# A change to a kernel

A Trainium2 kernel in raw Bass. Each change is traced through the code before it is run; then its result is given, and at the end why.

## The inputs

From the reference program:

~~~python
kernel_name = 'mk_gnn_preln_d1_gnn_r8_573406'
_drawn_inputs = setup_inputs
def setup_inputs(seed: int=0):
    np.random.seed(seed)
    _w = jnp.asarray
    def _rec_inputs():
        import jax
        import jax.numpy as jnp
        _gk = jax.random.key(seed)
        x = -0.000202 + 1 * jax.random.normal(jax.random.fold_in(_gk, 1), (6250, 128), jnp.float32)
        src = jax.random.randint(jax.random.fold_in(_gk, 2), (200000,), 0, 6250, jnp.int32)
        dst = jnp.minimum((6250 * jax.random.uniform(jax.random.fold_in(_gk, 3), (200000,)) ** 2.0).astype(jnp.int32), 49999)
        _o = jnp.argsort(dst, stable=True)
        src = src[_o]
        dst = dst[_o]
        edge_attr_128 = -5.16925e-05 + 1.00005 * jax.random.normal(jax.random.fold_in(_gk, 12), (200000, 128), jnp.float32)
        return (x, src, dst, edge_attr_128)
    x, src, dst, edge_attr_128 = _rec_inputs()
    def _L0_gnn_setup():
        import jax, jax.numpy as jnp
        import numpy as np
        C = 128
        N_NODES = 6250
        N_EDGES = 100000
        BN_EPS = 1e-05
        def batchnorm(h, w, b):
            mu = jnp.mean(h, axis=0)
            var = jnp.mean((h - mu) ** 2, axis=0)
            return (h - mu) * jax.lax.rsqrt(var + BN_EPS) * w + b
        key = jax.random.key(seed)
        ks = jax.random.split(key, 10)
        lim1 = 1.0 / np.sqrt(2 * C)
        lim2 = 1.0 / np.sqrt(2 * C)
        return {'x': jax.random.normal(ks[0], (N_NODES, C), dtype=jnp.float32), 'edge_index': jax.random.randint(ks[1], (2, N_EDGES), 0, N_NODES), 'edge_attr': jax.random.normal(ks[2], (N_EDGES, C), dtype=jnp.float32), 'u': jax.random.normal(ks[3], (256, C), dtype=jnp.float32), 'batch': jax.random.randint(ks[4], (N_NODES,), 0, 256), 'w1': jax.random.uniform(ks[5], (C, 2 * C), jnp.float32, -lim1, lim1), 'b1': jax.random.uniform(ks[6], (C,), jnp.float32, -lim1, lim1), 'bn1_w': jnp.ones((C,), jnp.float32), 'bn1_b': jnp.zeros((C,), jnp.float32), 'w2': jax.random.uniform(ks[7], (C, 2 * C), jnp.float32, -lim2, lim2), 'b2': jax.random.uniform(ks[8], (C,), jnp.float32, -lim2, lim2), 'bn2_w': jnp.ones((C,), jnp.float32), 'bn2_b': jnp.zeros((C,), jnp.float32)}
    _L0_gnn_all = _L0_gnn_setup()
    _L0_gnn_in = {k: v for k, v in _L0_gnn_all.items() if k in ('u', 'w1', 'b1', 'bn1_w', 'bn1_b', 'w2', 'b2', 'bn2_w', 'bn2_b')}
    del _L0_gnn_all
    return {'x': x, 'src': src, 'dst': dst, 'edge_attr_128': edge_attr_128, 'L0_gnn_u': _L0_gnn_in['u'], 'L0_gnn_w1': _L0_gnn_in['w1'], 'L0_gnn_b1': _L0_gnn_in['b1'], 'L0_gnn_bn1_w': _L0_gnn_in['bn1_w'], 'L0_gnn_bn1_b': _L0_gnn_in['bn1_b'], 'L0_gnn_w2': _L0_gnn_in['w2'], 'L0_gnn_b2': _L0_gnn_in['b2'], 'L0_gnn_bn2_w': _L0_gnn_in['bn2_w'], 'L0_gnn_bn2_b': _L0_gnn_in['bn2_b']}
def setup_inputs(seed=0):
    import zlib
    import numpy as np
    out = dict(_drawn_inputs(seed))
    spreads = {'L0_gnn_bn1_w': (1.0, 0.586),
     'L0_gnn_bn1_b': (0.0, 0.8),
     'L0_gnn_bn2_w': (1.0, 0.2),
     'L0_gnn_bn2_b': (0.0, 0.1)}
    factors = {'L0_gnn_b1': 8.0, 'L0_gnn_b2': 8.0}
    for name, (base, spread) in spreads.items():
        noise = np.random.default_rng([zlib.crc32(name.encode()), seed]).standard_normal(out[name].shape)
        drawn = base * np.exp(spread * noise) if base else spread * noise
        out[name] = jnp.asarray(drawn.astype(out[name].dtype))
    for name, factor in factors.items():
        out[name] = (out[name] * factor).astype(out[name].dtype)
    return out
~~~

## The kernel

This version passes the check below. Parts that the changes do not touch are left out, as marked.

~~~python
from contextlib import ExitStack
import concourse.bass as bass
from concourse import mybir
F32 = mybir.dt.float32
F32R = mybir.dt.float32r
BF16 = mybir.dt.bfloat16
I16 = mybir.dt.int16
I32 = mybir.dt.int32
U32 = mybir.dt.uint32
ALU = mybir.AluOpType
ACT = mybir.ActivationFunctionType
AX_X = mybir.AxisListType.X
ds = bass.ds
P = 128
K = 4
GE = P * K
U = 12
H = 3
CU = U // H
EB = 6
NPS = 3
PU = U // 2
WIN = 48
HALF = 64
BANK = 512
LN_EPS = 1e-5
# ... lines 27 to 34 stand in the diff
    if isinstance(value, int) and value <= 0:
        return
    eng.wait_ge(sem, value)
# ... lines 38 to 41 left out
def gnn_kernel(nc, x, src, dst, edge_attr, w1, b1, bn1_w, bn1_b, w2, b2, bn2_w, bn2_b, out):
    N, C = x.shape
    E = edge_attr.shape[0]
    assert C == P
    NT = -(-N // P)
    NP = NT * P
    N_LAST = N - (NT - 1) * P
    LTURNS = NT // LT
    assert LTURNS * LT == NT
    FULL = E // GE
# ... lines 52 to 54 left out
    LOOPED = TURNS * U
    TAIL_ROWS = (E - FULL * GE) // K
    assert 0 < TAIL_ROWS < P and FULL * GE + TAIL_ROWS * K == E
    GROUPS = FULL + 1
# ... lines 59 to 61 left out
    SPLIT_STEPS = 2 * LTURNS
    PICKED = range(SPLIT_STEPS + GAP, LOOPED, GAP)
    REGULAR = GROUPS - len(PICKED)
    assert FULL not in PICKED and PICKED[-1] < LOOPED
    X_TILES = 2
    X_TURNS = (NT - 1) // X_TILES
    assert X_TURNS * X_TILES == NT - 1 and 1 + X_TURNS < TURNS
    def picked_to(n):
# ... lines 70 to 75 stand in the diff
    ROW_CHUNKS = 8
    ROW_BATCH = P // (2 * ROW_CHUNKS)
    ROW_K = K - 1
    BY_ROWS = [next(n for n in range((f + 1) * ROW_CHUNKS * H + 8, GROUPS) if n not in PICKED)
               for f in range(FULL // H // ROW_CHUNKS - 1)]
    assert BY_ROWS[-1] < LOOPED
    def rows_of(n):
        return P if n < FULL else TAIL_ROWS
    CHUNKS = FULL // H
    SWIN = BANK
    NWIN = -(-N // SWIN)
    TABLE = max(NWIN * SWIN, N + WIN)
    PARTS = TURNS - 1
    COLS = -(-N // PARTS)
    assert PARTS <= P and PARTS * COLS <= TABLE and 2 * COLS <= GROUPS * K
# ... lines 91 to 94 left out
    assert TURNS3 * U3 == CHF and TURNS3 >= 3
    CH_TAIL = N - CHF * CH
    assert CH_TAIL <= P
    p_dram = nc.dram_tensor("p_table", [NP, C], F32, kind="Internal").ap()
# ... lines 99 to 104 stand in the diff
            return ctx.enter_context(nc.sbuf_tensor(name, shape, dt))
        def sb_over(name, base, shape, dt):
            return nc.alloc_sbuf_tensor_at(name, shape, dt, offset=base)
        def next_base():
            return -(-nc.sbuf_base // 32) * 32
        def sem(name):
            return ctx.enter_context(nc.semaphore(name))
        ps = ctx.enter_context(nc.psum_tensor("ps", [P, 8, BANK], F32))
        ident = sb("ident", [P, P])
        ones_bf = sb("ones_bf", [P, P], BF16)
# ... lines 115 to 120 left out
        src_all = w_all[:, :, :].rearrange("p a b -> p (a b)").bitcast(I32)
        wT = sb("wT", [P, 4, C])
        vecs = sb("vecs", [P, 6])
        x_base = next_base()
        x_sb = sb("x_sb", [P, NT, C])
        hT = sb("hT", [P, NP])
        agg_base = next_base()
        agg = sb("agg", [P, 2, TABLE])
        agg_flat = agg[:, :, :].rearrange("p a n -> p (a n)")
# ... lines 130 to 141 stand in the diff
        IB = BLK * GE
        assert 5 * IB <= 2 * TABLE
        raw = [agg_flat[:, i * IB:(i + 1) * IB] for i in range(5)]
# ... lines 145 to 147 left out
        dmin = sb("dmin", [P, BLK])
        dmax = sb("dmax", [P, BLK])
        dspan = sb("dspan", [P, BLK])
        dspan1 = sb("dspan1", [P, 1])
        span_all = sb("span_all", [1, 1])
        base_i = sb("base_i", [P, BLK], I32)
        edge_buf = sb("edge_buf", [P, 2 * EB + U + 4, GE])
        e_buf = edge_buf[:, 0:EB, :]
        z_buf = edge_buf[:, EB:2 * EB, :]
        g_buf = edge_buf[:, 2 * EB:2 * EB + U, :]
        t_buf = edge_buf[:, 2 * EB + U:, :]
        zi_buf = edge_buf[:, 0:U, :]
        f_buf = g_buf[:, 0:6, :]
        m_buf = g_buf[:, 6:12, :]
        hot_bf = sb("hot_bf", [P, NPS, K, WIN], BF16)
        hot_base = next_base()
# ... lines 164 to 172 stand in the diff
        bias_1 = sb("bias_1", [P, 2])
        minus_w = sb("minus_w", [P, 2])
        src_space = src_idx[:, :, :].rearrange("p g k -> p (g k)").bitcast(F32)
        cnt_part, inv_part = [src_space[0:PARTS, i * COLS:(i + 1) * COLS] for i in range(2)]
        bn_mv = sb("bn_mv", [P, 2])
        bn_k = sb("bn_k", [P, 5])
        stats2 = sb("stats2", [P, CHF + 1, 6])
        bn2_mv = sb("bn2_mv", [P, 2])
        bn2_k = sb("bn2_k", [P, 5])
# ... lines 182 to 224 left out
        g_in = [sem(f"g_in{s}") for s in range(U)]
        row_idx_in = [sem(f"row_idx_in{b}") for b in range(2)]
        rows_in = [sem(f"rows_in{b}") for b in range(2)]
        e_turned = sem("e_turned")
# ... lines 229 to 235 stand in the diff
        high_masked = sem("high_masked")
# ... lines 237 to 247 stand in the diff
        cnt_hot = sem("cnt_hot")
        cnt_ready = sem("cnt_ready")
        cnt_added = sem("cnt_added")
# ... lines 251 to 291 left out
        e_full = edge_attr[0:FULL * GE, :].rearrange("(g p k) c -> p g (k c)", p=P, k=K)
        e_tail = edge_attr[FULL * GE:E, :].rearrange("(p k) c -> p (k c)", k=K)
        out_full = out[0:CHF * CH, :].rearrange("(n t p) c -> p n t c", p=P, t=CH // P)
        def count(it, s):
            return it * U + s
# ... lines 297 to 306 stand in the diff
        turn_bank = [ps[:, U3 + b, :] for b in range(U3)]
        def edge_turns(eng, turn):
            turn(0, U)
            with eng.Fori(1, TURNS) as it:
                turn(it, U)
            turn(TURNS, SHORT)
        def scale_tiles(eng, it, tiles, scale):
            eng.wait_ge(ln_ready, it + 1)
            wait(eng, x_turned, it - 1)
# ... lines 316 to 318 left out
        def load_indices(eng, raw_idx, ids, landed):
            b0 = (BLK - 1) * P * GE
            eng.dma_start(raw_idx[:, 0:BLK - 1, :], ids[0:b0].rearrange("(j g e) -> g j e", g=P, e=GE)).then_inc(landed, 16)
            eng.dma_start(raw_idx[0:B_ROWS, BLK - 1, :], ids[b0:FULL * GE].rearrange("(g e) -> g e", e=GE)).then_inc(landed, 16)
            eng.dma_start(raw_idx[B_ROWS:B_ROWS + 1, BLK - 1, 0:TAIL_E],
                          ids[FULL * GE:E].rearrange("(g e) -> g e", g=1)).then_inc(landed, 16)
            eng.dma_start(raw_idx[B_ROWS:B_ROWS + 1, BLK - 1, TAIL_E:GE],
                          ids[FULL * GE:FULL * GE + GE - TAIL_E].rearrange("(g e) -> g e", g=1)).then_inc(landed, 16)
# ... lines 327 to 335 left out
        def _(sp):
# ... lines 337 to 350 left out
            for it in range(LTURNS):
                sp.wait_ge(p_kept, it + 1)
                sp.dma_start(p_view[:, it, :, :], x_sb[:, it * LT:(it + 1) * LT, :]).then_inc(p_out, 16)
            sp.wait_ge(x_turned, LTURNS)
            def load_edges(c):
                half = c % 2
# ... lines 357 to 363 stand in the diff
                z_complete(c * H + H)
                sp.dma_start(z_dram[c, :, :], z_buf[:, half * H:(half + 1) * H, :].rearrange("p a b -> p (a b)")).then_inc(z_out[half], 16)
            def load_bases():
# ... lines 367 to 370 left out
            def load_sources(j):
                n = PICKED[j]
                wait(sp, src_ready, j)
                sp.dma_start(src_all, src[n * GE:(n + 1) * GE].partition_broadcast(P)).then_inc(src_row_in, 16)
            row_src = src[0:FULL * GE].rearrange("(g p k) -> g k p", p=P, k=K)
            def load_row_indices(f):
                sp.dma_start(row_idx[:, f % 2, :], row_src[BY_ROWS[f]:BY_ROWS[f] + 1, ROW_K, :],
                             allow_slow_non_contiguous=True).then_inc(row_idx_in[f % 2], 16)
            def fetch_rows(c, half):
                f, part = divmod(c - 2, ROW_CHUNKS)
                if not 0 <= f < len(BY_ROWS):
                    return
                first = (part * 2 + half) * ROW_BATCH
                if first == 0:
# ... lines 385 to 391 stand in the diff
                for i, node in enumerate(nodes):
                    p = first + i
                    sp.dma_start(win_rows[p:p + 1, f % 2, :], p_dram[ds(node, 1), :]).then_inc(rows_in[f % 2], 16)
                if part == ROW_CHUNKS - 1 and half == 1 and f + 2 < len(BY_ROWS):
# ... lines 396 to 398 left out
            for c in range(CHUNKS):
                load_edges(c)
                fetch_rows(c, 0)
                if c == 1:
# ... lines 403 to 408 stand in the diff
                if c >= 2:
                    store_z(c - 2)
                fetch_rows(c, 1)
            sp.wait_ge(e_turned, FULL - H)
            sp.dma_start(e_buf[0:TAIL_ROWS, 0, :], e_tail).then_inc(e_in[0], 16)
            store_z(CHUNKS - 2)
            def store_rest():
                store_z(CHUNKS - 1)
                z_complete(GROUPS)
                sp.dma_start(z_dram[CHUNKS, :, 0:TAIL_E], z_buf[:, 0, 0:TAIL_E]).then_inc(z_out[0], 16)
# ... lines 419 to 421 left out
            def load_z(it, c):
                if isinstance(it, int) and it == 0 and c == 0:
                    sp.wait_ge(e_turned, GROUPS)
                    for landed in z_out:
                        sp.wait_ge(landed, 16 * U)
                if isinstance(it, int) and it == 0 and c == 2:
                    store_rest()
                    all_z_stored()
                    sp.wait_ge(z_counted, GROUPS)
                wait(sp, lin_ready, (it - 1) * PU + -(-(c * H + H) // 2))
                sp.dma_start(zi_buf[:, c * H:(c + 1) * H, :].rearrange("p a b -> p (a b)"),
                             z_dram[ds(it * CU + c, 1), :, :].rearrange("n p f -> (n p) f")).then_inc(z_in[c], 16)
            def invert_counts():
                sp.dma_start(cnt_dram.rearrange("(o n) -> o n", o=1), agg[0:1, 1, 0:PARTS * COLS]).then_inc(cnt_out, 16)
# ... lines 436 to 439 left out
            def take_inverse(n):
                sp.dma_start(agg[:, 1, ds(n * COLS, COLS)], inv_dram[ds(n * COLS, COLS)].partition_broadcast(P)).then_inc(inv_in, 16)
            def turn_c(it, groups):
# ... lines 443 to 447 left out
                if isinstance(it, int) and it == 0:
                    sp.wait_ge(cnt_added, GROUPS + 1)
# ... lines 450 to 456 left out
            with sp.If(wide < WIN):
                turn_c(0, U)
                sp.wait_ge(q_ready, PICKED[-1] + 1)
                with sp.Fori(1, 1 + X_TURNS) as it:
                    turn_c(it, U)
                    load_x_again((it - 1) * X_TILES, X_TILES)
                load_x_end()
                with sp.Fori(1 + X_TURNS, TURNS) as it:
                    turn_c(it, U)
                turn_c(TURNS, SHORT)
                sp.wait_ge(lin_ready, (TURNS - 1) * PU + -(-(SHORT + 1) // 2))
                sp.dma_start(zi_buf[:, SHORT, 0:TAIL_E], z_dram[CHUNKS, :, 0:TAIL_E]).then_inc(z_in[SHORT // H], 16)
            with sp.Else():
                sp.wait_ge(q_ready, PICKED[-1] + 1)
# ... lines 471 to 476 stand in the diff
                with sp.Fori(0, CHUNKS) as n:
                    for s in range(H):
                        sp.wait_ge(slow_elu, n * H + s + 1)
                        sp.dma_start(e_buf[:, 0, :], z_dram[ds(n, 1), :, s * GE:(s + 1) * GE].rearrange("n p f -> (n p) f")).then_inc(slow_in, 16)
                sp.wait_ge(slow_elu, FULL + 1)
                sp.dma_start(e_buf[:, 0, 0:TAIL_E], z_dram[CHUNKS, :, 0:TAIL_E]).then_inc(slow_in, 16)
                sp.wait_ge(slow_added, GROUPS * NWIN + 1)
# ... lines 484 to 487 left out
            def store_res(it, s):
                wait(sp, res_ready, it * U3 + s + 1)
                sp.dma_start(out_full[:, ds(it * U3 + s, 1), :, :].rearrange("p n t c -> p (n t) c"),
                             res_buf[:, s, :].rearrange("p (t c) -> p t c", c=C)).then_inc(res_out[s], 16)
# ... lines 492 to 495 left out
            sp.dma_start(out[CHF * CH:N, :], res_buf[0:CH_TAIL, 0, 0:C]).then_inc(res_out[0], 16)
# ... lines 497 to 500 left out
        def _(pool):
            pool.memset(src_raw[:, BLK - 1, :], 0).then_inc(idx_cleared, 1)
            pool.memset(dst_raw[:, BLK - 1, :], 0).then_inc(idx_cleared, 1)
            pool.memset(x_sb[:, NT - 1, :], 0.0).then_inc(x_cleared, 1)
            pool.memset(ident[:, :], 0.0).then_inc(ident_zero, 1)
# ... lines 506 to 516 left out
            for i in range(LTURNS):
                tiles = slice(i * LT, (i + 1) * LT)
                pool.wait_ge(ln_step, (i + 1) * LT)
                pool.tensor_tensor(rstd[:, tiles], ln_mv[:, tiles, 1], ln_eps[:, :], ALU.add).then_inc(ln_root, 1)
# ... lines 521 to 526 left out
            def gather(n):
                r = regular_to(n)
                rows = rows_of(n)
                for k in range(ROW_K if n in BY_ROWS else K):
# ... lines 531 to 534 left out
                    ).then_inc(g_in[r % U], 16)
            pool.wait_ge(idx_kept, 1)
            pool.wait_ge(p_out, 16 * LTURNS)
            for n in range(GROUPS):
                if n in PICKED:
                    continue
                r = regular_to(n)
# ... lines 542 to 548 stand in the diff
            pool.wait_ge(bn_step, 2)
            pool.tensor_tensor(bn_k[:, 0:1], bn_k[:, 0:1], minus_half[:, 0:1], ALU.pow).then_inc(bn_step, 1)
            def line(it, q, groups, cols):
                m = it * PU + q
                for c in sorted({2 * q // H, (2 * q + groups - 1) // H}):
                    pool.wait_ge(z_in[c], 16 * (it + 1))
                wait(pool, lin_turned, m - NPS + 1)
            def line_now(it, q, groups, cols):
                f = q % NPS * 2
                pool.tensor_scalar(f_buf[:, f:f + 2, :].rearrange("p a b -> p (a b)")[:, 0:cols],
                                   zi_buf[:, 2 * q:2 * q + 2, :].rearrange("p a b -> p (a b)")[:, 0:cols],
                                   bn_k[:, 1:2], bn_k[:, 4:5], ALU.mult, ALU.add).then_inc(lin_ready, 1)
            def turn_c(it, groups):
                for q in range(groups // 2):
                    after, slot = norm(it, q + 2, PU)
                    following = (after, slot, 2, 2 * GE)
# ... lines 565 to 567 left out
                    if not ends:
                        line(*following)
                        line_now(*following)
            pool.wait_ge(flag_ready, 1)
# ... lines 572 to 578 stand in the diff
                for it in range(TURNS):
                    turn_c(it, U)
                turn_c(TURNS, SHORT)
                pool.wait_ge(win_added, GROUPS)
            with pool.Else():
                pool.wait_ge(slow_added, GROUPS * NWIN + 1)
            pool.wait_ge(inv_in, 16 * PARTS)
            def ratio(it, s, cols):
                n = it * U3 + s
                cs = ds(n * CH, cols)
                wait(pool, mean_ready, n - U3 + 1)
                pool.tensor_tensor(ratio_buf[:, s, 0:cols], agg[:, 0, cs], agg[:, 1, cs], ALU.mult).then_inc(ratio_ready, 1)
            node_chunks(pool, ratio)
            pool.wait_ge(bn_step, 7)
            pool.tensor_scalar(bn2_k[:, 0:1], bn2_mv[:, 1:2], BN_EPS, None, ALU.add).then_inc(bn_step, 1)
# ... lines 594 to 596 left out
        def _(pe):
            pe.wait_ge(consts_ready, 7)
            pe.wait_ge(w_in, 32)
            for i, w in enumerate((w1_sb, w2_sb)):
                for j in range(2):
                    last = pe.transpose(ps[:, 6, (2 * i + j) * C:(2 * i + j + 1) * C], w[:, j * C:(j + 1) * C], ident[:, :])
            last.then_inc(w_turned, 1)
            def turn_indices(what, ready, value, first):
                pe.wait_ge(ready, value)
                for n in range(first, first + BLK):
                    if n >= 2:
                        pe.wait_ge(idx_kept, n - 1)
                    for k in range(K):
                        last = pe.transpose(ps[:, 7 - n % 2, k * P:(k + 1) * P], what[:, n - first, k:GE:K], ident[:, :])
                    last.then_inc(idx_turned, 1)
            pe.wait_ge(wT_ready, 2)
            def turn_x(it):
# ... lines 614 to 616 left out
                for t in range(LT):
                    last = pe.transpose(tr_bank[it % 2][:, t * P:(t + 1) * P], x_st[it % 2][:, t * P:(t + 1) * P], ident[:, :])
                last.then_inc(x_turned, 1)
            def table(it):
                pe.wait_ge(hT_kept, it + 1)
                wait(pe, p_kept, it - 1)
                for t in range(LT):
                    tile = it * LT + t
                    last = pe.matmul(p_bank[it % 2][:, t * P:(t + 1) * P], hT[:, tile * P:(tile + 1) * P], wT[:, 0, :], start=True, stop=True)
                last.then_inc(p_product, 1)
# ... lines 627 to 631 left out
            pe.wait_ge(p_kept, LTURNS - 1)
# ... lines 633 to 637 left out
            pe.transpose(ps[0:1, 6, 0:P], dspan1[:, 0:1], ident[:, :]).then_inc(span_turned, 1)
            pe.wait_ge(p_kept, LTURNS)
            pe.wait_ge(flag_ready, 1)
            def turn_edges(n):
                rows = rows_of(n)
                if n % H == 0:
                    pe.wait_ge(e_in[n // H % 2], 16 * (n // EB + 1))
                wait(pe, eT_ready, n - EDGE_BANKS + 1)
                for k in range(K):
                    last = pe.transpose(edge_bank[n % EDGE_BANKS][:, k * rows:(k + 1) * rows],
                                        e_buf[0:rows, n % EB, k * C:(k + 1) * C], ident[0:rows, 0:rows])
                last.then_inc(e_turned, 1)
            def product(n):
                edges = K * rows_of(n)
                pe.wait_ge(eT_ready, n + 1)
# ... lines 653 to 666 stand in the diff
                for k in range(K):
# ... lines 668 to 675 stand in the diff
                pe.wait_ge(node_hot_ready, order + 1)
                if order == 0:
                    pe.wait_ge(low_ready, LTURNS)
                    pe.wait_ge(high_ready, LTURNS)
                pe.matmul(pick_bank, p_high[:, a, :], node_hot[order % RING], start=(a == 0), stop=False)
                last = pe.matmul(pick_bank, p_low[:, a, :], node_hot[order % RING], start=False, stop=False)
                last.then_inc(node_hot_used, 1)
            def window_counts(n):
                rows = rows_of(n)
                pe.wait_ge(cnt_hot, n + 1)
                wait(pe, cnt_added, n + 1)
                for k in range(K):
                    last = pe.matmul(cnt_bank, ones_bf[0:rows, :], hot_bf[0:rows, n % NPS, k, :],
                                     start=(k == 0), stop=(k == K - 1))
                last.then_inc(cnt_ready, 1)
            turn_edges(0)
            for n in range(GROUPS):
                if n + 1 < GROUPS:
                    turn_edges(n + 1)
                for block_now in blocks_of(n):
                    pick_rows(*block_now)
# ... lines 697 to 704 stand in the diff
            def turn_lines(it, q, groups, rows):
                m = it * PU + q
                f = q % NPS * 2
                pe.wait_ge(lin_ready, m + 1)
                wait(pe, elu_ready, m - 2 + 1)
                for g in range(groups):
                    for k in range(K):
                        last = pe.transpose(pair_bank[q % 2][0:rows, g, k * C:(k + 1) * C],
                                            f_buf[:, f + g, k * rows:(k + 1) * rows], ident[:, :])
                last.then_inc(lin_turned, 1)
            def windows(it, q, groups, rows):
# ... lines 716 to 718 left out
                wait(pe, rows_copied, m)
                for k in range(K):
                    for g in range(groups):
                        last = pe.matmul(ps[g * HALF:(g + 1) * HALF, 4, 0:C], one_hot[0:rows, q % NPS, g, k, :],
                                         m_buf[0:rows, q % NPS * 2 + g, k * C:(k + 1) * C],
                                         start=(k == 0), stop=(k == K - 1), tile_position=(0, g * HALF))
                last.then_inc(win_ready, 1)
            def turn_windows(it, q, groups):
# ... lines 727 to 729 left out
                wait(pe, win_added, 2 * (m - 1))
                pe.transpose(ps[:, 6 + q % 2, 0:used], win_rows[0:used, q % 2, :], ident[0:used, 0:used]).then_inc(win_turned, 1)
            def turn_c(it, groups):
                for q in range(groups // 2):
                    turn_lines(it, q, 2, P)
                    before, slot = norm(it, q - 2, PU)
                    if exists(before):
                        windows(before, slot, 2, P)
                    before, slot = norm(it, q - 3, PU)
# ... lines 739 to 752 left out
            with pe.Else():
                def slow_group(n, rows):
                    pe.wait_ge(slow_elu, n + 2)
                    for k in range(K):
                        last = pe.transpose(edge_bank[0][0:rows, k * C:(k + 1) * C],
                                            z_buf[:, 0, k * rows:(k + 1) * rows], ident[:, :])
                    last.then_inc(slow_turned, 1)
                    with pe.Fori(0, NWIN) as w:
# ... lines 761 to 768 left out
                        for k in range(K):
                            last = pe.matmul(win_bank[1][:, :], ones_bf[0:rows, :], hot[:, k, :].bitcast(BF16)[:, 1:2 * SWIN:2],
# ... lines 771 to 782 left out
            def turn_nodes(it, s, cols):
# ... lines 784 to 786 left out
                for t in range(-(-cols // P)):
                    rows = min(P, cols - t * P)
                    last = pe.transpose(turn_bank[s][0:rows, t * C:(t + 1) * C], node_buf[:, s, t * P:t * P + rows], ident[:, :])
# ... lines 790 to 793 left out
        def _(act):
            act.dma_start(w1_sb, w1).then_inc(w_in, 16)
            act.dma_start(w2_sb, w2).then_inc(w_in, 16)
            def keep_indices(kept, first):
                for n in range(first, first + BLK):
# ... lines 799 to 801 left out
                    act.activation(kept[:, j * P:j * P + size, :].rearrange("p g k -> p k g"),
                                   ps[:, 7 - n % 2, :].rearrange("p (k g) -> p k g", k=K)[:, :, 0:size], ACT.Copy).then_inc(idx_kept, 1)
# ... lines 804 to 808 left out
            def keep_table(it):
                act.wait_ge(p_product, it + 1)
                act.activation(x_sb[:, it * LT:(it + 1) * LT, :].rearrange("p t c -> p (t c)"), p_bank[it % 2], ACT.Copy).then_inc(p_kept, 1)
# ... lines 812 to 821 left out
            keep_indices(abs_dst, 2 * BLK)
            def keep_eT(n):
                edges = K * rows_of(n)
                act.wait_ge(e_turned, n + 1)
                wait(act, q_ready, n - NPS + 1)
                act.activation(t_buf[:, n % NPS, 0:edges], edge_bank[n % EDGE_BANKS][:, 0:edges], ACT.Copy).then_inc(eT_ready, 1)
            def keep_z(n):
                edges = K * rows_of(n)
                act.wait_ge(q_ready, n + 1)
# ... lines 831 to 843 stand in the diff
                act.activation(p_high[:, i * LT:(i + 1) * LT, :].rearrange("p t c -> p (t c)"), high_now[:, :], ACT.Copy).then_inc(high_ready, 1)
            act.wait_ge(vec_in, 16 * 6)
            keep_eT(0)
            for n in range(GROUPS):
                if n + 1 < GROUPS:
                    keep_eT(n + 1)
                keep_z(n)
# ... lines 851 to 857 stand in the diff
                act.wait_ge(lin_turned, m + 1)
                wait(act, win_ready, m - NPS + 1)
                f = q % NPS * 2
                b = q % 2 * 2
                act.activation(m_buf[0:rows, f:f + groups, :], ps[0:rows, b:b + groups, :], ACT.Exp,
                               bias=minus_one[0:rows, 0:1]).then_inc(exp_ready, 1)
            def copy_rows(it, q, groups):
# ... lines 865 to 867 left out
                wait(act, win_turned, m - 2 + 1)
                act.activation(win_rows[0:used, q % 2, :], ps[0:used, 4, 0:C], ACT.Copy).then_inc(rows_copied, 1)
            def turn_c(it, groups):
                for q in range(groups // 2):
                    exponent(it, q, 2, P)
                    before, slot = norm(it, q - 2, PU)
# ... lines 874 to 911 left out
        def _(dve):
# ... lines 913 to 950 left out
            dve.tensor_reduce(span_all[:, :], ps[0:1, 6, 0:P], AX_X, ALU.max).then_inc(span_step, 1)
# ... lines 952 to 954 left out
            dve.memset(agg[:, 1, :], 0.0).then_inc(cnt_added, 1)
            dve.wait_ge(base_in, 16)
            def statistics(n):
# ... lines 958 to 981 stand in the diff
                dve.tensor_scalar(high_now[:, :].bitcast(I32), chunk.bitcast(I32), HIGH_BITS, None, ALU.bitwise_and).then_inc(high_masked, 1)
                dve.wait_ge(high_masked, i + 1)
                dve.tensor_tensor(p_low[:, i * LT:(i + 1) * LT, :].rearrange("p t c -> p (t c)"), chunk, high_now[:, :],
                                  ALU.subtract).then_inc(low_ready, 1)
            def clear_one_hot():
                dve.wait_ge(node_hot_used, len(PICKED) * NT)
                dve.memset(one_hot[:, :, :, :, :].rearrange("p n g k w -> p (n g k w)"), 0.0).then_inc(hot_cleared, 1)
            def clear_sums(part):
                size = TABLE // 4
                dve.wait_ge(node_hot_used, len(PICKED) * NT)
                dve.memset(agg[:, 0, part * size:(part + 1) * size], 0.0).then_inc(sums_cleared, 1)
            def gather_looped():
                dve.wait_ge(z_counted, LOOPED)
                dve.memset(late_stats[:, 0:1], float(LOOPED * GE)).then_inc(late_step, 1)
                dve.bn_aggr(late_stats[:, 1:3], stats[:, :, :].rearrange("p n f -> p (n f)")).then_inc(late_step, 1)
                dve.wait_ge(late_step, 2)
                dve.tensor_scalar(late_stats[:, 2:3], late_stats[:, 2:3], float(LOOPED * GE), None, ALU.mult).then_inc(late_step, 1)
# ... lines 999 to 1004 left out
            def count_hot(n):
                rows = rows_of(n)
                wait(dve, cnt_ready, n - NPS + 1)
                hot(hot_bf[0:rows, n % NPS, :, :], n, 1, rows, iota[:, 0:WIN]).then_inc(cnt_hot, 1)
            def add_counts(n):
# ... lines 1010 to 1012 left out
                table = agg[:, 1, ds(base, WIN)]
                dve.tensor_tensor(table, table, cnt_bank, ALU.add).then_inc(cnt_added, 1)
            count_hot(0)
            for n in range(GROUPS + 1):
                if n > 0:
# ... lines 1018 to 1025 stand in the diff
                    statistics(n - 1)
                if n < SPLIT_STEPS and n % 2 == 0:
                    split_low(n // 2)
# ... lines 1029 to 1034 left out
            def bn_scale(mv, k, weight, minus_weight, shift, first):
# ... lines 1036 to 1039 left out
                dve.scalar_tensor_tensor(out=k[:, 4:5], in0=mv[:, 0:1], scalar=k[:, 2:3], in1=shift,
                                         op0=ALU.mult, op1=ALU.add).then_inc(bn_step, 1)
            dve.tensor_scalar(bias_1[:, 0:1], vecs[:, 1:2], 1.0, None, ALU.add).then_inc(late_step, 1)
            dve.tensor_scalar(bias_1[:, 1:2], vecs[:, 4:5], 1.0, None, ALU.add).then_inc(late_step, 1)
# ... lines 1044 to 1046 left out
            dve.wait_ge(z_counted, GROUPS)
# ... lines 1048 to 1051 left out
            def elu(it, q, groups, rows):
# ... lines 1053 to 1055 left out
                edges = m_buf[0:rows, f:f + groups, :]
# ... lines 1057 to 1078 left out
            LAG_C = 3
            def turn_c(it, groups):
                for q in range(groups // 2):
# ... lines 1082 to 1084 left out
                    before, slot = norm(it, q - LAG_C, PU)
# ... lines 1086 to 1096 left out
            with dve.If(wide < WIN):
# ... lines 1098 to 1102 left out
                for q in range(SHORT // 2 - LAG_C, SHORT // 2):
                    for g in range(2):
                        add_window(*norm(TURNS, q, PU), g)
# ... lines 1106 to 1111 stand in the diff
                dve.memset(agg[:, 1, :], 0.0).then_inc(slow_added, 1)
                dve.wait_ge(slow_added, 1)
                def slow_group(n, rows):
                    line = z_buf[:, 0, 0:K * rows]
# ... lines 1116 to 1118 left out
                    dve.tensor_scalar(line, e_buf[:, 0, 0:K * rows], bn_k[:, 1:2], bn_k[:, 4:5], ALU.mult, ALU.add).then_inc(slow_lin, 1)
# ... lines 1120 to 1123 left out
                    dve.tensor_copy(now, abs_dst[:, ds(n, 1), :].rearrange("p n k -> p (n k)")).then_inc(slow_dst, 1)
                    with dve.Fori(0, NWIN) as w:
# ... lines 1126 to 1128 left out
                        for k in range(K):
                            last = dve.tensor_scalar(z_buf[:, 2 + k, :], iota[:, :], now[:, k:k + 1], None, ALU.is_equal)
                        last.then_inc(slow_hot, 1)
# ... lines 1132 to 1135 left out
                        dve.tensor_tensor(table, table, ps[:, 6:8, :], ALU.add).then_inc(slow_added, 1)
# ... lines 1137 to 1151 left out
            def node_elu(it, s, cols):
                n = it * U3 + s
                line = node_buf[:, s, 0:cols]
# ... lines 1155 to 1167 left out
            LAG = 2
            for first, second in ((mean, node_statistics), (node_elu, residual)):
                if second is residual:
                    dve.wait_ge(x_again, 16 * (X_TURNS + 1))
                def turn_nodes(it, chunks, cols):
                    for s in range(chunks):
                        first(it, s, cols)
                        before, slot = norm(it, s - LAG, U3)
# ... lines 1176 to 1209 left out
~~~

## The check

Each version is built for the chip and then run in the instruction-level simulator with its race detector on. The run must end, and the outputs must be finite and agree with the reference within bounds. A version can fail by a data race, a semaphore race, a deadlock, NaN or inf, wrong values, a read of memory that it has not written, or a refusal by the build. The simulator fills memory that was never written with NaN and refuses most reads of bytes that still belong to an earlier tile.

## Change 1, to the kernel above

~~~diff
--- before.py
+++ after.py
@@ -27,8 +27,8 @@
 BN_EPS = 1e-5
 LT = 7
 ACT_TILES = 3
-GAP = 10
-RING = 5
+GAP = 11
+RING = 8
 HIGH_BITS = -4096
 EDGE_BANKS = 2
 def wait(eng, sem, value):
@@ -70,6 +70,7 @@
         return sum(1 for g in PICKED if g < n)
     def regular_to(n):
         return n - picked_to(n)
+    REGULAR_GROUPS = [n for n in range(GROUPS) if n not in PICKED]
     def blocks_of(step):
         return [(j * NT + a, j, a) for j, g in enumerate(PICKED) for a in range(NT)
                 if g - (GAP - 1) + a * (GAP - 1) // NT == step]
@@ -99,6 +100,7 @@
     z_dram = nc.dram_tensor("z_edges", [CHUNKS + 1, P, H * GE], F32, kind="Internal").ap()
     cnt_dram = nc.dram_tensor("counts", [PARTS * COLS], F32, kind="Internal").ap()
     inv_dram = nc.dram_tensor("inverse_counts", [PARTS * COLS], F32, kind="Internal").ap()
+    abs_dram = nc.dram_tensor("abs_dst_dram", [P, GROUPS * K], F32, kind="Internal").ap()
     base_dram = nc.dram_tensor("base_row_dram", [BLK * P], I32, kind="Internal").ap()
     with ExitStack() as ctx:
         def sb(name, shape, dt=F32):
@@ -130,12 +132,13 @@
         LC = LT * P
         p_high = sb_over("p_high", x_base, [P, NT, C], F32R)
         p_low = sb_over("p_low", agg_base, [P, NT, C], F32R)
-        src_16 = agg[:, 0, NT * C:NT * C + GE // 2].bitcast(I16)
-        assert NT * C + GE // 2 <= TABLE
         node_id = sb("node_id", [P, NT])
         src_idx = sb("src_idx", [P, GROUPS, K], I32)
         rel_dst = sb("rel_dst", [P, GROUPS, K])
+        abs_base = next_base()
         abs_dst = sb("abs_dst", [P, GROUPS, K])
+        node_hot_c = sb_over("node_hot_c", abs_base, [P, 3, GE], F32R)
+        assert 3 * GE <= GROUPS * K
         base_row = sb("base_row", [1, BLK * P], I32)
         flag = sb("flag", [1, 1], I32)
         row_idx = sb("row_idx", [1, 2, P], I32)
@@ -164,9 +167,9 @@
         one_hot = sb("one_hot", [P, NPS, 2, K, HALF])
         node_hot_a = sb_over("node_hot_a", hot_base, [P, 3, GE], F32R)
         rest_base = next_base()
-        node_hot_b = sb("node_hot_b", [P, RING - 3, GE], F32R)
+        node_hot_b = sb("node_hot_b", [P, RING - 6, GE], F32R)
         high_now = sb_over("high_now", rest_base, [P, LC], F32)
-        node_hot = [node_hot_a[:, i, :] for i in range(3)] + [node_hot_b[:, i, :] for i in range(RING - 3)]
+        node_hot = [node_hot_a[:, i, :] for i in range(3)] + [node_hot_b[:, i, :] for i in range(RING - 6)] + [node_hot_c[:, i, :] for i in range(3)]
         win_rows = sb("win_rows", [P, 2, C])
         stats = sb("stats", [P, LOOPED, 6])
         late_stats = sb("late_stats", [P, 3 + 6 * (GROUPS - LOOPED)])
@@ -229,7 +232,6 @@
         eT_ready = sem("eT_ready")
         q_ready = sem("q_ready")
         q_saved = sem("q_saved")
-        g_turned = sem("g_turned")
         picked_saved = sem("picked_saved")
         src_row_in = sem("src_row_in")
         high_ready = sem("high_ready")
@@ -237,11 +239,12 @@
         low_ready = sem("low_ready")
         src_ready = sem("src_ready")
         node_hot_ready = sem("node_hot_ready")
+        abs_out = sem("abs_out")
+        abs_in = sem("abs_in")
         node_hot_used = sem("node_hot_used")
         sums_cleared = sem("sums_cleared")
         x_again = sem("x_again")
         z_counted = sem("z_counted")
-        z_saved = sem("z_saved")
         bn_step = sem("bn_step")
         late_step = sem("late_step")
         bn1_ready = sem("bn1_ready")
@@ -297,10 +300,10 @@
         tr_bank = [ps[:, b:b + 2, :].rearrange("p a b -> p (a b)")[:, 0:LT * P] for b in (0, 4)]
         p_bank = [ps[:, b:b + 2, :].rearrange("p a b -> p (a b)")[:, 0:LT * P] for b in (2, 6)]
         edge_bank = [ps[:, b, :] for b in range(EDGE_BANKS)]
-        z_bank = ps[:, 2, :]
+        z_bank = [ps[:, 2 + 2 * b, :] for b in range(2)]
         pick_bank = ps[:, 3, :]
-        g_bank = [ps[:, 4 + b, :] for b in range(2)]
         cnt_bank = ps[:, 6, 0:WIN]
+        src_bank = [ps[:, 5 + 2 * b, :] for b in range(2)]
         win_bank = [ps[:, 6 + b, :] for b in range(2)]
         iota_row = ps[:, 5, 0:WIN]
         y_bank = [ps[:, b, :] for b in range(U3)]
@@ -357,7 +360,7 @@
                 wait(sp, e_turned, c * H - EB + H)
                 sp.dma_start(e_buf[:, half * H:(half + 1) * H, :], e_full[:, c * H:(c + 1) * H, :]).then_inc(e_in[half], 16)
             def z_complete(n):
-                wait(sp, z_saved, regular_to(n))
+                wait(sp, q_saved, regular_to(n))
                 wait(sp, picked_saved, picked_to(n))
             def store_z(c):
                 half = c % 2
@@ -385,7 +388,7 @@
                     sp.wait_ge(p_out, 16 * LTURNS)
                     sp.wait_ge(row_idx_in[f % 2], 16 * (f // 2 + 1))
                     if f >= 2:
-                        sp.wait_ge(g_turned, regular_to(BY_ROWS[f - 2]) + 1)
+                        sp.wait_ge(q_ready, BY_ROWS[f - 2] + 1)
                 _, nodes = nc.values_load_multi_w_load_instructions(
                     row_idx[0:1, f % 2, first:first + ROW_BATCH], engines=(mybir.EngineType.SP,), min_val=0, max_val=N - 1,
                     skip_runtime_bounds_check_because="node numbers are below N")
@@ -403,6 +406,7 @@
                     load_bases()
                     sp.wait_ge(idx_kept, 3 * BLK)
                     load_sources(0)
+                    sp.dma_start(abs_dram, abs_dst[:, :, :].rearrange("p g k -> p (g k)")).then_inc(abs_out, 16)
                 for j in range(1, len(PICKED)):
                     if (PICKED[j] - GAP) // H - 1 == c:
                         load_sources(j)
@@ -471,6 +475,7 @@
                 with sp.Fori(0, X_TURNS) as n:
                     load_x_again(n * X_TILES, X_TILES)
                 load_x_end()
+                sp.dma_start(abs_dst[:, :, :].rearrange("p g k -> p (g k)"), abs_dram).then_inc(abs_in, 16)
                 store_rest()
                 all_z_stored()
                 sp.wait_ge(z_counted, GROUPS)
@@ -542,7 +547,9 @@
                 if n == H:
                     pool.wait_ge(idx_kept, BLK)
                 if r % H == 0:
-                    wait(pool, g_turned, min(r - U + H, REGULAR - U))
+                    before = min(r - U + H, REGULAR - U)
+                    if before > 0:
+                        pool.wait_ge(q_ready, REGULAR_GROUPS[before - 1] + 1)
                 gather(n)
             pool.wait_ge(bn_step, 1)
             pool.tensor_scalar(bn_k[:, 0:1], bn_mv[:, 1:2], BN_EPS, None, ALU.add).then_inc(bn_step, 1)
@@ -572,7 +579,7 @@
             wide = pool.value_load(flag[0:1, 0:1], min_val=0, max_val=N)
             with pool.If(wide < WIN):
                 pool.wait_ge(bn1_ready, 1)
-                pool.wait_ge(g_turned, REGULAR)
+                pool.wait_ge(q_ready, GROUPS)
                 for q in range(2):
                     line(0, q, 2, 2 * GE)
                     line_now(0, q, 2, 2 * GE)
@@ -653,14 +660,14 @@
                 if n in PICKED:
                     pe.matmul(pick_bank[:, 0:edges], wT[:, 1, :], t_buf[:, n % NPS, 0:edges], start=False, stop=True).then_inc(q_ready, 1)
                 else:
-                    wait(pe, q_saved, regular_to(n))
-                    pe.matmul(z_bank[:, 0:edges], wT[:, 1, :], t_buf[:, n % NPS, 0:edges], start=True, stop=True).then_inc(q_ready, 1)
-            def turn_gathered(n):
+                    r = regular_to(n)
+                    wait(pe, q_saved, r - 1)
+                    pe.matmul(z_bank[r % 2][:, 0:edges], wT[:, 1, :], t_buf[:, n % NPS, 0:edges], start=True, stop=False)
+            def add_gathered(n):
                 r = regular_to(n)
                 rows = rows_of(n)
                 missing = sum(1 for g in BY_ROWS if g <= n and regular_to(g) % U == r % U)
                 pe.wait_ge(g_in[r % U], 16 * (K * (r // U + 1) - missing))
-                wait(pe, z_saved, r - 1)
                 if n in BY_ROWS:
                     f = BY_ROWS.index(n)
                     pe.wait_ge(rows_in[f % 2], 16 * P * (f // 2 + 1))
@@ -668,8 +675,9 @@
                     gathered = g_buf[0:rows, r % U, k * C:(k + 1) * C]
                     if n in BY_ROWS and k == ROW_K:
                         gathered = win_rows[0:rows, f % 2, :]
-                    last = pe.transpose(g_bank[r % 2][:, k * rows:(k + 1) * rows], gathered, ident[0:rows, 0:rows])
-                last.then_inc(g_turned, 1)
+                    last = pe.matmul(z_bank[r % 2][:, k * rows:(k + 1) * rows], gathered, ident[0:rows, 0:rows],
+                                     start=False, stop=(k == K - 1), is_transpose=True)
+                last.then_inc(q_ready, 1)
             def pick_rows(order, j, a):
                 if a == 0:
                     wait(pe, picked_saved, j)
@@ -697,8 +705,8 @@
                 window_counts(n)
                 product(n)
                 if n not in PICKED:
-                    turn_gathered(n)
-            pe.wait_ge(z_saved, REGULAR)
+                    add_gathered(n)
+            pe.wait_ge(q_saved, REGULAR)
             pe.wait_ge(picked_saved, len(PICKED))
             pe.wait_ge(cnt_added, GROUPS + 1)
             pair_bank = [ps[:, 2 * b:2 * b + 2, :] for b in range(2)]
@@ -831,13 +839,12 @@
                 if n % H == 0:
                     wait(act, z_out[n // H % 2], 16 * (n // EB))
                 wait(act, z_counted, n - EB + 1)
-                bank, saved = (pick_bank, picked_saved) if n in PICKED else (z_bank, q_saved)
+                bank, saved = (pick_bank, picked_saved) if n in PICKED else (z_bank[regular_to(n) % 2], q_saved)
                 act.activation(z_buf[:, n % EB, 0:edges], bank[:, 0:edges], ACT.Identity, bias=vecs[:, 5:6]).then_inc(saved, 1)
             def spread_sources(j):
                 act.wait_ge(src_row_in, 16 * (j + 1))
-                wait(act, node_hot_ready, j * NT)
-                act.activation(src_16.rearrange("p (k g) -> p k g", k=K),
-                               src_all.rearrange("p (g k) -> p k g", k=K), ACT.Copy).then_inc(src_ready, 1)
+                wait(act, node_hot_ready, (j - 1) * NT)
+                act.activation(src_bank[j % 2].rearrange("p (k g) -> p k g", k=K), src_all.rearrange("p (g k) -> p k g", k=K), ACT.Copy).then_inc(src_ready, 1)
             def split_high(i):
                 act.wait_ge(low_ready, i + 1)
                 act.wait_ge(p_out, 16 * LTURNS)
@@ -851,7 +858,7 @@
                 if n < SPLIT_STEPS and n % 2 == 1:
                     split_high(n // 2)
                 for j, g in enumerate(PICKED):
-                    if n == g - GAP - 1:
+                    if n == g - GAP - 3:
                         spread_sources(j)
             def exponent(it, q, groups, rows):
                 m = it * PU + q
@@ -958,24 +965,19 @@
                 if n in PICKED:
                     dve.wait_ge(picked_saved, picked_to(n) + 1)
                 else:
-                    dve.wait_ge(z_saved, regular_to(n) + 1)
+                    dve.wait_ge(q_saved, regular_to(n) + 1)
                 if n >= LOOPED:
                     own = late_stats[:, 3 + 6 * (n - LOOPED):9 + 6 * (n - LOOPED)]
                 else:
                     own = stats[:, n, :]
                 dve.bn_stats(own, z_buf[:, n % EB, 0:K * rows_of(n)]).then_inc(z_counted, 1)
-            def add_gathered(n):
-                r = regular_to(n)
-                edges = K * rows_of(n)
-                line = z_buf[:, n % EB, 0:edges]
-                dve.wait_ge(g_turned, r + 1)
-                dve.wait_ge(q_saved, r + 1)
-                dve.tensor_tensor(line, line, g_bank[r % 2][:, 0:edges], ALU.add).then_inc(z_saved, 1)
             def match_nodes(order, j, a):
                 if a == 0:
                     dve.wait_ge(src_ready, j + 1)
+                if order == 0:
+                    dve.wait_ge(abs_out, 16)
                 wait(dve, node_hot_used, order - RING + 1)
-                dve.tensor_scalar(node_hot[order % RING], src_16, node_id[:, a:a + 1], None, ALU.is_equal).then_inc(node_hot_ready, 1)
+                dve.tensor_scalar(node_hot[order % RING], src_bank[j % 2], node_id[:, a:a + 1], None, ALU.is_equal).then_inc(node_hot_ready, 1)
             def split_low(i):
                 chunk = x_sb[:, i * LT:(i + 1) * LT, :].rearrange("p t c -> p (t c)")
                 wait(dve, high_ready, i)
@@ -1018,8 +1020,6 @@
                     add_counts(n - 1)
                 if n + 1 < GROUPS:
                     count_hot(n + 1)
-                if n > 0 and n - 1 not in PICKED:
-                    add_gathered(n - 1)
                 for block_next in blocks_of(n + 1):
                     match_nodes(*block_next)
                 if n > 0:
@@ -1106,6 +1106,7 @@
                 add_window(TURNS, SHORT // 2, 0)
             with dve.Else():
                 dve.tensor_scalar(bn_k[:, 3:4], bn_k[:, 4:5], 1.0, None, ALU.subtract).then_inc(slow_bias, 1)
+                dve.wait_ge(abs_in, 16)
                 for ahead in (slow_elu, slow_turned, slow_win):
                     dve.engine_nop().then_inc(ahead, 1)
                 dve.wait_ge(cnt_added, GROUPS + 1)
~~~

### Trace

1. The diff, in order.
- `GAP` 10→11, `RING` 5→8. This moves `PICKED`, `REGULAR`, `blocks_of` and `BY_ROWS`.
- `REGULAR_GROUPS` and `abs_dram` are added.
- `src_16` is dropped. `node_hot_c` (3 slots) lies over `abs_dst`.
- `node_hot_b` has `RING - 6` slots and `node_hot` joins a, b and c.
- `g_turned` and `z_saved` are removed; `abs_out` and `abs_in` are added.
- `z_bank` becomes banks 2 and 4, `src_bank` banks 5 and 7; `g_bank` goes.
- SP: `z_complete` uses `q_saved`, `fetch_rows` uses `q_ready`, and abs_dst is saved and restored.
- Pool: the gather wait moves to `q_ready`.
- PE: `product` leaves the group open and `add_gathered` accumulates by transposes.
- ACT: `keep_z` picks the bank, `spread_sources` writes PSUM, and it runs at `g - GAP - 3`.
- DVE: statistics wait `q_saved`, `add_gathered` is removed, `match_nodes` reads `src_bank`, and the slow path waits `abs_in`.

2. Constants. E=200000 and GE=512 give FULL=390, GROUPS=391, TAIL_ROWS=80. N=6250 gives NT=49, LTURNS=7, SPLIT_STEPS=14. With LOOPED=384, `PICKED = range(25, 384, 11)` is 25, 36, ..., 377, or 33 groups, so REGULAR=358. FULL is not picked. The asserts hold.

3. Does the counter `q_ready` still mean group n? A picked product increments once, a regular one only in `last.then_inc(q_ready, 1)` of `add_gathered(n)`. PE goes in order, so the value is n+1 after group n. `keep_z` waits n+1, and `keep_eT` waits n-2. This closes.

4. Is a z bank overwritten before ACT reads it? `wait(pe, q_saved, r - 1)`: at r=2 it needs 1, the save of r=0, in bank 2. At r=357 it needs 356, so r=355 is saved. Closed. Banks 2, 3, 4, 5, 6, 7 serve z0, pick, z1, src0, counts, src1, and 0 and 1 serve edges, so no two of these uses share a bank.

5. Accumulation. The product with `start=True` covers columns 0:edges, setting the bits; four fp32 transposes with `start=False` then add to 128 columns each (80 in the tail). The Trainium skill's PSUM page limits its "never accumulates" to transposes of 1- or 2-byte elements, and says that an fp32 transpose sets the bit. Operands are `gathered` [rows, 128] and `ident[0:rows, 0:rows]`, giving [128, rows]. Shapes fit. Between product and transposes no other matmul enters that bank.

6. Gather slots. At r=12, before=min(3, 346)=3 and Pool waits `REGULAR_GROUPS[2] + 1` = 3. At r=357, before=346, which covers r=345, the former user of slot 9. The `fetch_rows` wait on `BY_ROWS[f - 2] + 1` follows the last read of `win_rows`. Phase C waits `q_ready` 391 before `f_buf` covers `g_buf`. Closed.

7. Source spreading. `src_bank[j % 2]` was last read by pick j-2, and `(j - 1) * NT` readies cover orders through pick j-2. `load_sources(j)` waits `src_ready` j. Could ACT stall for the load? For j=1, g=36, ACT spreads at n=22; SP loads at c=25//3-1=7, needing e_turned 18 and z_complete(15). Both are earlier than ACT's step 22, so no cycle. The write is 4-byte fp32 to PSUM, legal, and node numbers are exact.

8. `abs_dst` overlay. 3·512=1536 ≤ 391·4=1564. SP saves after `idx_kept` 3·BLK, and DVE waits `abs_out` 16 at order 0, before slots 5, 6, 7. The slow branch waits `abs_in` 16; its load comes after SP's wait `q_ready` 378, which follows the last pick matmul. Closed as far as the lines show.

9. The slots 3 and 4 sit in `node_hot_b`, at `rest_base`, where `high_now` [P, 896] also lies: slot 3 is columns 0:512 and slot 4 is 512:1024. Who orders the last read of `high_now` before the first write of slot 3?
Last reader: ACT's `split_high(i)` copies `high_now[:, :]` into `p_high`, at ACT step n=2i+1, the last being i=6 at n=13.
Writer: `match_nodes(order 3)`. The first pick is g=25, a·10//49=0 for a=0..4, so step is 25-10=15, taken at DVE n=14 through `blocks_of(n + 1)`. Orders 0 to 4 are written there, so slots 3 and 4 are too.

10. Waits of DVE up to that write. `src_ready` ≥ 1 at a=0: spread 0 runs at ACT n = 25-11-3 = 11, before `split_high(6)` at n=13. Under the old constants, g=24 and the spread came at 24-10-1=13, after `split_high(6)` in the same body, so that wait had covered the read. It now does not.
`wait(dve, node_hot_used, order - RING + 1)` with order 3 or 4 gives -4 or -3: skipped. `split_low(6)` at n=12 waits on ACT only for `high_ready` 6, that is `split_high(5)`. `abs_out` comes from an SP DMA at c=1.

11. Could another chain carry it? At DVE n=13, `statistics(12)` waits on `keep_z(12)`, ACT n=12. At n=14 the counts of group 13 come from PE `window_counts(13)`, preceded by `turn_edges(14)`, needing eT_ready 13, which is `keep_eT(12)` at ACT n=11, and by group 12's products, needing `keep_eT(12)` and older saves. `statistics(13)` stands after the matches. The removed DVE `add_gathered(13)` would have waited for `keep_z(13)`, still before `split_high(6)`. PE's `high_ready` wait of 7 is in `pick_rows`, and DVE does not wait for any pick before order 8. No chain reaches `split_high(6)`.

12. Weighing. ACT's read of `high_now` and DVE's write of `node_hot_b` slots 3 and 4 overlap in bytes with nothing ordering them. A detector of ordering meets this on every schedule at group 14; a late ACT would also corrupt `p_high`. The fp32 accumulating transpose is a smaller risk, at the build or in values. The forecast is a data race on the bytes shared by `high_now` and `node_hot_b`.

Verdict before the run: it fails with a data race (chance of passing: 8 in 100).

### Result

The version read memory that it had not written, or went out of bounds.

~~~text
RuntimeError: Attempt to read data for sbuf tensor high_now_53 (id: 39) accessed memory that's potentially conflicting with
  - node_hot_b (line 107, 
~~~

## Trying a fix

Steps 9 to 11 found this. The message, cut after `node_hot_b (line 107,`, names `high_now_53` as read: `split_high(6)` after the slot-3 write. DVE must wait for `high_ready` 7; order 0 precedes every ring write and leaves the earlier spread in place.

~~~diff
--- before.py
+++ after.py
@@ -977,4 +977,5 @@
                 if order == 0:
                     dve.wait_ge(abs_out, 16)
+                    dve.wait_ge(high_ready, LTURNS)
                 wait(dve, node_hot_used, order - RING + 1)
                 dve.tensor_scalar(node_hot[order % RING], src_bank[j % 2], node_id[:, a:a + 1], None, ALU.is_equal).then_inc(node_hot_ready, 1)
~~~

Seven `high_ready` increments put every read of `high_now` before slots 3 and 4 are written. ACT reaches `split_high(6)` at n=13 after `q_ready` 14 and `low_ready` 7, neither of which needs DVE's matches at n=14, so no cycle appears. The remaining risks are the values of the accumulating fp32 transposes, which a run stopped near group 14 has not compared, and left-out readers of `abs_dst`. A pass is likelier than not. Chance of passing: 77 in 100.

The patched version passed the check.

The patched version passed, so the wait closes the ordering without a deadlock, and the accumulating fp32 transposes and the `abs_dst` overlay gave values within bounds on the branch that ran; it was not run on a chip. The reload of `abs_dst` and the wait on `abs_in` stand only in the `Else` branches, and the printed result does not show whether the run took them. Other readers of `abs_dst` may stand in left-out lines, so for those the overlay rests on the pass and not on the printed code. The patch cures the fault. Standing at order 0, it also holds slots 0 to 2, which share no bytes with `high_now`, so their matches can no longer overlap the last split. The same wait at order 3 would spare them.

## Why change 1 failed

The deciding rule is the check's statement that most reads of bytes that still belong to an earlier tile are refused: here `node_hot_b` had written the bytes before the late read through `high_now`. Before the change spread 0 ran in ACT's step 13, behind the last split in the same loop body, so DVE's wait on `src_ready` covered that read too. A chip can be harmed too: the Trainium skill's architecture page says engines run in parallel and unsynchronised access is a real hazard, so one-hot values could land in `p_high`.

The trace in hindsight. Steps 9 to 11 reached the real pair, and their numbers recount correctly. The error is in step 12, which turned "nothing orders them" into "a data race" without asking which check fires first.

Step 11 had already shown that DVE can reach its write before ACT's last split. In that order the late read goes through a name whose bytes another tensor has since written, and the ownership check refuses it. The trace spoke of such a late ACT only as corruption of `p_high`.

Step 12 also listed the accumulating fp32 transpose as a lesser risk. The patched version keeps it, so neither the build nor the simulated values object; the chip is not settled by that.

To carry over. When a spread or a similar producer moves earlier, list every read or write that its semaphore covered only by program order, here the last `high_now` read behind `src_ready`. If the unordered pair lies in two tensors sharing bytes, expect the ownership check on a late read through the old name as well as the race detector.
